# A change to a kernel

A Trainium2 kernel in Tile. Each change is traced through the code before it is run; then its result is given, and at the end why.

## The inputs

From the reference program:

~~~python
kernel_name = 'mk_gnn_preln_d1_gnn_r8_e49cb8'
_drawn_inputs = setup_inputs
def setup_inputs(seed: int=0):
    np.random.seed(seed)
    _w = jnp.asarray
    def _rec_inputs():
        import jax
        import jax.numpy as jnp
        _gk = jax.random.key(seed)
        x = -0.0003713 + 1 * jax.random.normal(jax.random.fold_in(_gk, 1), (6250, 256), jnp.float32)
        src = jax.random.randint(jax.random.fold_in(_gk, 2), (100000,), 0, 6250, jnp.int32)
        dst = jax.random.randint(jax.random.fold_in(_gk, 3), (100000,), 0, 6250, jnp.int32)
        _o = jnp.argsort(dst, stable=True)
        src = src[_o]
        dst = dst[_o]
        return (x, src, dst)
    x, src, dst = _rec_inputs()
    def _L0_gnn_setup():
        import jax, jax.numpy as jnp
        import numpy as np
        N = 6250
        E = 100000
        C = 256
        NOUT = 64
        NL = 4
        def _glorot(key, shape):
            fan_in, fan_out = (shape[-2], shape[-1])
            lim = np.sqrt(6.0 / (fan_in + fan_out)).astype(np.float32)
            return jax.random.uniform(key, shape, jnp.float32, -lim, lim)
        key = jax.random.key(seed)
        ks = jax.random.split(key, 16)
        inp = {'x': jax.random.normal(ks[0], (N, C), jnp.float32), 'src': jax.random.randint(ks[1], (E,), 0, N, jnp.int32), 'dst': jax.random.randint(ks[2], (E,), 0, N, jnp.int32), 'W1s': _glorot(ks[3], (NL - 1, C, C)), 'b1s': jax.random.normal(ks[4], (NL - 1, C), jnp.float32) * 0.01, 'W2s': _glorot(ks[5], (NL - 1, C, C)), 'b2s': jax.random.normal(ks[6], (NL - 1, C), jnp.float32) * 0.01, 'W3s': _glorot(ks[7], (NL - 1, C, C)), 'b3s': jax.random.normal(ks[8], (NL - 1, C), jnp.float32) * 0.01, 'cW1': _glorot(ks[9], (C, C)), 'cb1': jax.random.normal(ks[10], (C,), jnp.float32) * 0.01, 'cW2': _glorot(ks[11], (C, NOUT)), 'cb2': jax.random.normal(ks[12], (NOUT,), jnp.float32) * 0.01, 'cW3': _glorot(ks[13], (NOUT, C)), 'cb3': jax.random.normal(ks[14], (C,), jnp.float32) * 0.01}
        return inp
    _L0_gnn_all = _L0_gnn_setup()
    _L0_gnn_in = {k: v for k, v in _L0_gnn_all.items() if k in ('W1s', 'b1s', 'W2s', 'b2s', 'W3s', 'b3s', 'cW1', 'cb1', 'cW2', 'cb2', 'cW3', 'cb3')}
    del _L0_gnn_all
    return {'x': x, 'src': src, 'dst': dst, 'L0_gnn_W1s': _L0_gnn_in['W1s'], 'L0_gnn_b1s': _L0_gnn_in['b1s'], 'L0_gnn_W2s': _L0_gnn_in['W2s'], 'L0_gnn_b2s': _L0_gnn_in['b2s'], 'L0_gnn_W3s': _L0_gnn_in['W3s'], 'L0_gnn_b3s': _L0_gnn_in['b3s'], 'L0_gnn_cW1': _L0_gnn_in['cW1'], 'L0_gnn_cb1': _L0_gnn_in['cb1'], 'L0_gnn_cW2': _L0_gnn_in['cW2'], 'L0_gnn_cb2': _L0_gnn_in['cb2'], 'L0_gnn_cW3': _L0_gnn_in['cW3'], 'L0_gnn_cb3': _L0_gnn_in['cb3']}
def setup_inputs(seed=0):
    import zlib
    import numpy as np
    out = dict(_drawn_inputs(seed))
    spreads = {}
    factors = {'x': 36.531,
     'L0_gnn_b1s': 64.0,
     'L0_gnn_b2s': 39.015,
     'L0_gnn_b3s': 29.823,
     'L0_gnn_cb1': 200.0,
     'L0_gnn_cb2': 200.0,
     'L0_gnn_cb3': 200.0}
    for name, (base, spread) in spreads.items():
        noise = np.random.default_rng([zlib.crc32(name.encode()), seed]).standard_normal(out[name].shape)
        drawn = base * np.exp(spread * noise) if base else spread * noise
        out[name] = jnp.asarray(drawn.astype(out[name].dtype))
    for name, factor in factors.items():
        out[name] = (out[name] * factor).astype(out[name].dtype)
    return out
~~~

## The kernel

This version passes the check below. Parts that the changes do not touch are left out, as marked.

~~~python
import math
from contextlib import ExitStack
import concourse.bass as bass
import concourse.tile as tile
from concourse import mybir
from concourse.masks import make_identity
from concourse._compat import with_exitstack
F32 = mybir.dt.float32
I32 = mybir.dt.int32
U8 = mybir.dt.uint8
U16 = mybir.dt.uint16
F32R = mybir.dt.float32r
BF16 = mybir.dt.bfloat16
AF = mybir.ActivationFunctionType
OP = mybir.AluOpType
PSUM = bass.MemoryType.PSUM
DRAM = bass.MemoryType.DRAM
P = 128
def reach(edges, nodes, blocks, z=4.0):
    m, f, caps, d = blocks * P, 0.0, [], 0
    up, down = math.log(1.0 / nodes), math.log(1.0 - 1.0 / nodes)
    for d in range(64):
        f = min(1.0, f + math.exp(math.lgamma(edges + 1) - math.lgamma(d + 1)
                                  - math.lgamma(edges - d + 1) + d * up + (edges - d) * down))
        while len(caps) < blocks and m * f - z * math.sqrt(m * f * (1.0 - f)) >= P * (len(caps) + 1):
            caps.append(d)
# ... lines 27 to 48 left out
):
    nc = tc.nc
    N, C = x.shape
    (E,) = src.shape
    NLAYER = W1s.shape[0]
    NOUT = cW2.shape[1]
    EPS = 1e-5
    KC = C // P
# ... lines 57 to 64 left out
    GN = 4
# ... lines 66 to 81 left out
    slots = dram.tile([P * NSLOT, 1], I32, name="slots")
# ... lines 83 to 85 left out
    def rows_io(ap, t0, n, sb, load):
        whole = n if t0 + n < NT or LAST == P else n - 1
        got = []
        if whole:
            d = ap[t0 * P:(t0 + whole) * P, :].rearrange("(t p) c -> p t c", p=P)
            s = sb[:, :whole, :]
            got.append(nc.sync.dma_start(out=s if load else d, in_=d if load else s))
        if whole < n:
            d = ap[(t0 + whole) * P:N, :]
            s = sb[:LAST, whole, :]
            got.append(nc.sync.dma_start(out=s if load else d, in_=d if load else s))
        return got
    def load_x(pool, t0, n):
        xt = pool.tile([P, GN, C], F32, name="xt", bufs=3)
        if t0 + n == NT and LAST < P:
            nc.vector.memset(xt[:, n - 1, :], 0.0)
        rows_io(x, t0, n, xt, True)
        return xt
    acc3 = acc.rearrange("p (t c) -> p t c", c=C)
    def norm_relu(pool):
        for t0, n in groups:
            xt = load_x(pool, t0, n)
            for i in range(n):
                stats = pool.tile([P, nc.vector.BN_STATS_DIM], F32, name="stats")
                nc.vector.bn_stats(stats, xt[:, i, :])
# ... lines 111 to 117 left out
                nc.vector.tensor_scalar(h, xt[:, i, :], mv[:, 0:1], rstd[:, 0:1],
# ... lines 119 to 121 left out
    with tc.tile_pool(name="prep", bufs=1) as prep, tc.tile_pool(
# ... lines 123 to 125 left out
    ) as pps, tc.tile_pool(name="prep_ps1", bufs=1, space=PSUM) as pps1:
# ... lines 127 to 160 left out
        before = prep.tile([P, P], F32, name="before")
        nc.vector.tensor_scalar(before, before_i, 0.0, None, op0=OP.is_gt)
# ... lines 163 to 175 left out
        tiles = prep.tile([P, NB], F32, name="tiles")
# ... lines 177 to 183 left out
        nc.tensor.matmul(prior, before, cnt, start=True, stop=True)
# ... lines 185 to 194 left out
        first = prep.tile([P, 1], F32, name="first")
        nc.vector.tensor_copy(first[:NB], start_t[:NB])
        begun = prep.tile([P, NSLOT], F32, name="begun")
        nc.vector.tensor_scalar(begun[:NT], iota_t[:NT], first[:NT, 0:1], None, op0=OP.is_ge)
        for s in range(0, NSLOT, 512):
            w = min(512, NSLOT - s)
            row = pps1.tile([1, 512], F32, name="row")
            nc.tensor.matmul(row[:, :w], ones[:NT, :1], begun[:NT, s:s + w], start=True, stop=True)
            nc.vector.tensor_scalar(off[:, s:s + w], row[:, :w], -1.0, float(C),
# ... lines 204 to 211 left out
        slot = prep.tile([P, EC], I32, name="slot")
# ... lines 213 to 215 left out
        nc.vector.tensor_scalar(slot, slot, 7, None, op0=OP.arith_shift_right)
        addr = prep.tile([P, EC], I32, name="addr")
        nc.vector.scalar_tensor_tensor(addr, lane, float(NSLOT), slot, op0=OP.mult, op1=OP.add)
        scatters = []
        for c in range(EC):
# ... lines 221 to 228 left out
            scatters.append(st.ins)
        norm_relu(norm)
        held = prep.tile([P, NSLOT], I32, name="held")
        ld = nc.sync.dma_start(out=held, in_=slots.rearrange("(p t) one -> p (t one)", p=P))
        for st in scatters:
            tc.add_manual_dep(
                ld.ins, st.name,
                mybir.DependencyInfo(mybir.DependencyClass.Sync, mybir.DependencyReason.DATA),
                reason="the scatters don't wait for each other",
            )
        nc.vector.tensor_scalar(idx, held, 7, None, op0=OP.arith_shift_right)
# ... lines 240 to 242 left out
    wpool = ctx.enter_context(tc.tile_pool(name="weights", bufs=1))
# ... lines 244 to 261 left out
    for l in range(NLAYER):
        layers.append((
# ... lines 264 to 271 left out
    work = ctx.enter_context(tc.tile_pool(name="work", bufs=2))
# ... lines 273 to 276 left out
    def aggregate(table):
        rows, hot, at = {}, {}, {}
# ... lines 279 to 286 left out
        with tc.manual_schedule(engines={mybir.EngineType.DVE}):
            for j in range(AHEAD):
                ready(j)
            for j in range(NTILE):
                if j % GR == 0:
                    _, at = nc.values_load_multi_w_load_instructions(
# ... lines 293 to 312 left out
    def mlp(weights, mid, table):
        w1, b1, w2, b2, w3, b3 = weights
        for t0, n in groups:
# ... lines 316 to 325 left out
            if table is None:
                xt = load_x(work, t0, n)
                nc.gpsimd.tensor_tensor(xt[:, :n, :], xt[:, :n, :],
                                        b3[:, None, :].to_broadcast([P, n, C]), OP.add)
                o = work.tile([P, GN, C], F32, name="o")
            for i in range(0, n, 2):
                m = min(2, n - i)
                ps = ps_m.tile([P, 2, C], F32, name="ps")
                for q in range(m):
                    cols = slice((i + q) * P, (i + q + 1) * P)
                    if table is None:
                        nc.tensor.matmul(ps[:, q, :], h2[:mid, 0, cols], w3, start=True, stop=True)
                    else:
                        for c in range(KC):
                            nc.tensor.matmul(ps[:, q, :], h2[:, c, cols], w3[:, c, :],
                                             start=(c == 0), stop=(c == KC - 1))
                if table is None:
                    nc.vector.tensor_tensor(o[:, i:i + m, :], ps[:, :m, :], xt[:, i:i + m, :], OP.add)
                else:
                    nc.vector.tensor_tensor(acc3[:, t0 + i:t0 + i + m, :], ps[:, :m, :],
                                            b3[:, None, :].to_broadcast([P, m, C]), OP.add)
# ... lines 347 to 384 left out
):
    nc = tc.nc
    N, C = x.shape
    (E,) = src.shape
    NLAYER = W1s.shape[0]
    NOUT = cW2.shape[1]
    EPS = 1e-5
    KC = C // P
# ... lines 393 to 396 left out
    GSUB = 64 // GD
# ... lines 398 to 401 left out
    W = 512
# ... lines 403 to 424 left out
    KS = [sum(n for _, n in g) for g in nodes_of]
# ... lines 426 to 469 left out
    mats = [dram.tile([P, n, NT * P], U8, name=f"mat{p}")
            for p, n in enumerate([4] * (BUILT // 4) + [BUILT % 4] * (BUILT % 4 > 0))]
    def rows_io(ap, t0, n, sb, load):
        whole = n if t0 + n < NT or LAST == P else n - 1
        got = []
        if whole:
            d = ap[t0 * P:(t0 + whole) * P, :].rearrange("(t p) c -> p t c", p=P)
            s = sb[:, :whole, :]
            got.append(nc.sync.dma_start(out=s if load else d, in_=d if load else s))
        if whole < n:
            for r0, r1 in ((0, LAST // 16 * 16), (LAST // 16 * 16, LAST)):
                d = ap[(t0 + whole) * P + r0:(t0 + whole) * P + r1, :]
                s = sb[r0:r1, whole, :]
                got.append(nc.sync.dma_start(out=s if load else d, in_=d if load else s))
# ... lines 484 to 492 left out
    def wrote(key, ins, scattered=False):
        for name, alone in written.setdefault(key, []):
            if scattered or alone:
                tc.declare_no_dep(ins.ins, name, reason="each row is written once")
        written[key].append((ins.ins.name, scattered))
# ... lines 498 to 506 left out
    def load_w(name, ap, pool, queue, **kw):
        k = ap.shape[0] // P
        w = pool.tile([P, k, ap.shape[1]], F32, name=name, **kw)
        queue.dma_start(out=w, in_=ap.rearrange("(k p) n -> p k n", p=P))
# ... lines 511 to 533 left out
    def fused(pool, w3_aps, w1_aps):
        loaded = []
        def load(l):
            if l < NLAYER:
                loaded.append((load_w("w3", w3_aps[l], pool, nc.scalar, bufs=2),
# ... lines 539 to 542 left out
        for l in range(NLAYER):
            w3, w1 = loaded[l]
            w3t = pool.tile([P, KC, C], F32, name="w3t", bufs=1)
            for k in range(KC):
                ps = ps_m.tile([P, W], F32, name="ps")
                for i in range(KC):
                    nc.tensor.transpose(ps[:, i * P:(i + 1) * P], w3[:, i, k * P:(k + 1) * P],
# ... lines 550 to 552 left out
            nc.gpsimd.tensor_copy(b3b, b3[l][:, :, None].to_broadcast([P, KC, P]))
# ... lines 554 to 566 left out
    def after(ins, reason, what=None):
# ... lines 568 to 575 left out
    def ask(n):
        for _ in range(min(n, len(asks))):
# ... lines 578 to 583 left out
    def look(pool):
        firsts_i = pool.tile([1, EB], I32, name="near_i", bufs=1)
        with nc.allow_non_contiguous_dma(reason="each tile's first destination"):
            nc.sync.dma_start(out=firsts_i, in_=bass.AP(tensor=dst.tensor, offset=dst.offset,
                                                        ap=[[0, 1], [P, EB]]))
        FAR = 1 << 20
# ... lines 590 to 625 left out
        at = pool.tile([P, 1], F32, name="at_f", bufs=1)
# ... lines 627 to 660 left out
        first = pool.tile([P, GSUB + 1], F32, name="first", bufs=1)
        nc.vector.tensor_scalar(first[:NSUB], less[:NSUB], at[:NSUB, 0:1], None, op0=OP.add)
        starts = pool.tile([NSUB, GSUB], I32, name="starts", bufs=1)
        nc.vector.tensor_scalar(starts, first[:NSUB, :GSUB], float(E - P), None, op0=OP.min)
        wd = pool.tile([P, GSUB, P], I32, name="wd", bufs=1)
        for q in range(GSUB):
            asks.append((wd[:NSUB, q, :], starts[:, q:q + 1]))
# ... lines 668 to 670 left out
        nc.vector.tensor_copy(whole[:NSUB], first[:NSUB, 0:1].to_broadcast([NSUB, P]))
# ... lines 672 to 676 left out
        for q0 in range(0, GSUB, H):
# ... lines 678 to 684 left out
            nc.vector.tensor_tensor(r[:NSUB], hi[:NSUB],
                                    node[:NSUB, cut, None].to_broadcast([NSUB, H, P]), OP.subtract)
# ... lines 687 to 725 left out
        nc.vector.scalar_tensor_tensor(wrong[:NSUB, 2:3], first[:NSUB, GSUB:], float(E),
# ... lines 727 to 745 left out
    def ranking(pool):
# ... lines 747 to 750 left out
        nc.gpsimd.tensor_copy(what[:, :, 0], place[:, 0:1].to_broadcast([P, NS]))
# ... lines 752 to 759 left out
        row = pool.tile([P, 2], F32, name="row", bufs=1)
        nc.vector.memset(row[:, 0:1], 0.0)
        for t in range(1, GD):
            nc.vector.tensor_scalar(row[:, 1:2], place, float(SUB * t), float(P - 1), op0=OP.is_ge,
                                    op1=OP.mult)
            nc.vector.tensor_tensor(row[:, 0:1], row[:, 0:1], row[:, 1:2], OP.add)
        nc.vector.tensor_scalar(row[:, 1:2], row[:, 0:1], 0.0, None, op0=OP.is_gt)
# ... lines 767 to 769 left out
        nc.vector.tensor_scalar(lag, lag, row[:, 0:1], None, op0=OP.add)
        this = pool.tile([P, P], F32, name="f", bufs=1)
        nc.vector.tensor_scalar(this, lag, 0.0, None, op0=OP.is_equal)
        nc.vector.tensor_scalar(lag, lag, -1.0, row[:, 1:2], op0=OP.is_equal, op1=OP.mult)
# ... lines 774 to 802 left out
        for d in range(2):
            hot = pool.tile([P, D2, NS], BF16, name=("f", "hi")[d], bufs=1)
            nc.vector.tensor_tensor(hot, deg[:, None, :].to_broadcast([P, D2, NS]),
                                    colf[:, d * D2:(d + 1) * D2, None].to_broadcast([P, D2, NS]),
                                    OP.is_equal)
            hots.append(hot)
# ... lines 809 to 811 left out
        at = pool.tile([P, NS], I32, name="at_i", bufs=1)
# ... lines 813 to 815 left out
        last = pool.tile([P, 1], F32, name="at_f", bufs=1)
        runs, pss = [], []
        def counts(d):
            for left in (one_b, upon):
# ... lines 820 to 822 left out
                pss.append(ps)
        counts(0)
        yield
        for d in range(2):
            run = pool.tile([P, D2, NS], F32, name=("rel", "near")[d], bufs=1)
            runs.append(run)
            flat = run.rearrange("p d g -> p (d g)")
            nc.vector.tensor_tensor_scan(flat, one_f[:, 0:1].to_broadcast([P, D2 * NS]),
                                         pss[2 * d][:, :D2 * NS], 0.0 if d == 0 else last[:, 0:1],
                                         op0=OP.mult, op1=OP.add)
            if d == 0:
                nc.vector.tensor_copy(last, flat[:, D2 * NS - 1:])
# ... lines 835 to 854 left out
    def normed(pool, ps_t, ps_z):
# ... lines 856 to 862 left out
        def load(t0):
# ... lines 864 to 867 left out
            for got in rows_io(x, t0, n, xs[t0], True):
                if t0 == 2 * G:
                    after(got, "the near edges come first", landed)
        def moments(s):
# ... lines 872 to 878 left out
            if (i0 + n) % G == 0 or i0 + n == NT:
# ... lines 880 to 883 left out
                stds.append((s, t0, m, std))
        def settle(s):
            while stds and stds[0][0] <= s:
                _, t0, m, std = stds.pop(0)
# ... lines 888 to 957 left out
    with tc.manual_schedule():
        with tc.tile_pool(name="prep", bufs=2) as prep, tc.tile_pool(
            name="ps_t", bufs=2, space=PSUM
        ) as ps_t, tc.tile_pool(name="ps_z", bufs=2, space=PSUM) as ps_z:
# ... lines 962 to 994 left out
            for h, _ in enumerate(rows, 4 * NLAYER):
# ... lines 996 to 1005 left out
        work = ctx.enter_context(tc.tile_pool(name="work", bufs=1))
        mat = {}
        weights = {}
        def load_weights(l):
            w2 = load_w("w2", W2s[l] if l < NLAYER else cW2, work, nc.sync)
            if l < NLAYER:
                w3 = work.tile([P, KC + 1, C], F32, name="w3")
                nc.sync.dma_start(out=w3.rearrange("p k c -> p (k c)"), in_=w31d[l])
            else:
                w3 = late.tile([2 * NOUT, C], F32, name="cw3", bufs=1)
                for o in (0, NOUT):
                    nc.sync.dma_start(out=w3[o:o + NOUT], in_=cW3)
                row = late.tile([P, C], F32, name="cb3r", bufs=1)
                nc.sync.dma_start(out=row, in_=bass.AP(tensor=cb3.tensor, offset=cb3.offset,
                                                       ap=[[0, P], [1, C]]))
                w3 = (w3, row)
            weights[l] = w2, w3
        batches = []
        for slot in range(BUILT):
# ... lines 1025 to 1027 left out
            if slot == TOP:
                batches.append((slot, None, 1, GSUB - BATCH))
        hot = {}
        pairs = {}
        def pair(hots, k):
            if k < len(batches):
                slot, s, half, q0 = batches[k]
                if s is None:
                    pairs[slot, 2] = hots.tile([P, 3, BATCH, 2], BF16, name="more", bufs=1)
                    nc.vector.tensor_copy(pairs[slot, 2], extra[:, :, :, None].to_broadcast(
                        [P, 3, BATCH, 2]))
                elif q0 == 0:
                    pairs[slot, half] = hots.tile([P, 3, GSUB, 2], BF16, name="pairs", bufs=3)
                    nc.scalar.copy(pairs[slot, half],
                                   clT[:, :, :, s, None].to_broadcast([P, 3, GSUB, 2]))
        def compare(o, values, which, op):
# ... lines 1044 to 1048 left out
            else:
                values = values.rearrange("p (n t) -> p n t", t=2)[:, None, :, :].to_broadcast(shape)
            nc.vector.tensor_tensor(o, values, which[:, :, None, :].to_broadcast(shape), op)
# ... lines 1052 to 1057 left out
        def low_hot(hots, k):
            if k < len(batches):
# ... lines 1060 to 1063 left out
                hot[k].append(lo)
# ... lines 1065 to 1073 left out
        def build(hots, ats, ps_b):
# ... lines 1075 to 1079 left out
            for k, (slot, s, half, q0) in enumerate(batches):
                if half == 0 and q0 == 0:
                    at = own_at[0] = ats.tile([P, NT, P], U8, name="at", bufs=2)
                more = k + 1 < len(batches) and batches[k + 1][1] is None
                sets = [hot.pop(k)] if held is None else [held, hot.pop(k)]
# ... lines 1085 to 1089 left out
                if more:
                    held = sets[0]
# ... lines 1092 to 1094 left out
                for m in range(BATCH):
                    for i, (hi, lo) in enumerate(sets):
                        mm = nc.tensor.matmul(bp[:, m * HW:(m + 1) * HW], lo[:, m, :], hi[:, m, :],
                                              start=(i == 0), stop=(i == len(sets) - 1))
                passed(SLOW if now[0] < PRE else BUILD * len(sets), mm)
# ... lines 1100 to 1123 left out
            at = chunks.tile([P, 4, CH * P], U8, name="at", bufs=5)
# ... lines 1125 to 1131 left out
        due, jobs, now, free = [], [], [0], [0]
        def later(n, fn):
            due.append((now[0] + n, fn))
        def job(first, last, fn):
            jobs.append((now[0] + first, now[0] + last, fn))
        queue = []
        def step(visit):
            g = queue[0]
            first, last = g["first"], g["last"]
            if now[0] < max(first, free[0]) or not (
                    visit or last <= now[0] or any(o["hurry"] for o in queue)):
                return
            g["steps"].pop(0)()
            free[0] = now[0] + (2 if g["hurry"] else 4)
            if g["steps"]:
                g["first"], g["last"] = now[0] + g["far"], now[0] + g["far"] + SPAN
            else:
                queue.pop(0)
        def tick(layer):
            now[0] += 1
            run = [f for t, f in due if t <= now[0]]
            due[:] = [(t, f) for t, f in due if t > now[0]]
# ... lines 1154 to 1156 left out
            for task in list(jobs):
                first, last, fn = task
                if first <= now[0] and (visit or last <= now[0]):
                    jobs.remove(task)
                    fn()
            if queue:
# ... lines 1163 to 1167 left out
        def split(j, m, z):
            nc.scalar.copy(XY[:, j:j + m, :C], z[:, :m, :])
            later(1, lambda: nc.vector.tensor_tensor(XY[:, j:j + m, C:], z[:, :m, :],
                                                     XY[:, j:j + m, :C].bitcast(F32), OP.subtract))
        def reload(l, j):
            if (l, j) in used and (l, j) in kept and l < NLAYER:
                wanted.append((l, j))
                bring()
        def bring():
            while wanted and lent[0] < BACK:
# ... lines 1178 to 1187 left out
                        for name in spread.get(l, ()):
                            tc.declare_no_dep(g.ins, name, reason="other rows are read")
                        waits(g, lies[l, j], "these rows were stored before")
                def back(j=j, z=z):
                    split(j, 1, z)
                    later(1, given)
                later(5, back)
        def given():
            lent[0] -= 1
            bring()
        first_x = {}
        def ask_first():
            assert not lent[0] and not wanted
            b0, n = panels[NLAYER][-1]
            for kind, b in [("s", 0)] + seq[b0:b0 + n]:
                z = first_x[kind, b] = work.tile([P, 1, C], F32, name="back", bufs=BACK)
                if kind == "s":
                    got = nc.gpsimd.indirect_dma_start(
                        out=z[:, 0, :], out_offset=None, in_=x[:, :],
                        in_offset=bass.IndirectOffsetOnAxis(ap=ids[:, b:b + 1], axis=0))
                    after(got, "rows are asked for evenly over a layer")
                else:
                    rows_io(x, b, 1, z, True)
                later(12, lambda z=z: nc.vector.tensor_tensor(
                    z[:, 0, :], z[:, 0, :], weights[NLAYER][1][1], OP.add))
        def mlp(l, blocks, h1, hurry, far):
            n = len(blocks)
            w = n * P
            end = l == NLAYER
            soon = 1 if hurry else 2
            h2, xts = [], []
            key = f"table{l + 1}"
            def runs_of(i, m):
                part = [(i + q, 1, *blocks[i + q]) for q in range(m)]
                if m == 2 and part[0][2] == "u" and part[1][2:] == ("u", part[0][3] + 1):
                    return [(i, 2, "u", part[0][3])]
                return part
            def second(i):
                if i == 0:
                    h2.append(work.tile([P, KC, W], F32, name="h2"))
                ps = ps_m.tile([P, W], F32, name="ps")
                for c in range(KC):
                    mm = nc.tensor.matmul(ps[:, :w], weights[l][0][:, c, i * P:(i + 1) * P],
                                          h1[:, c, :w], start=(c == 0), stop=(c == KC - 1))
                    passed(w * FULL32, mm)
                later(soon, lambda: nc.scalar.activation(h2[0][:, i, :w], ps[:, :w], AF.Relu,
                                                         bias=b2[l][:, i:i + 1]))
            front = -(-n // 2)
            def head_second():
                h2.append(work.tile([P, KC, W], F32, name="h2"))
                ps = ps_m.tile([P, W], F32, name="ps")
                halves = [(o, f, m) for o, f, m in ((0, 0, front), (NOUT, front, n - front)) if m]
                for c in range(KC):
                    for o, f, m in halves:
                        mm = nc.tensor.matmul(ps[o:o + NOUT, :m * P], weights[l][0][:, c, :],
                                              h1[:, c, f * P:(f + m) * P], start=(c == 0),
                                              stop=(c == KC - 1))
                    passed(front * P * FULL32, mm)
                def act():
                    for p1, c0, c1 in ((P, 0, n - front), (NOUT, n - front, front)):
                        if c1 > c0:
                            nc.scalar.activation(h2[0][:p1, 0, c0 * P:c1 * P],
                                                 ps[:p1, c0 * P:c1 * P], AF.Relu,
                                                 bias=b2[l][:p1, 0:1])
                later(soon, act)
            def head_rows():
                if hurry:
                    return
                for o, f, m in ((0, 0, front), (NOUT, front, n - front)):
                    if not m:
                        continue
                    xt = late.tile([P, 2, C], F32, name="xt", bufs=4)
                    for i, k, kind, b in runs_of(f, m):
                        if kind == "s":
                            got = nc.gpsimd.indirect_dma_start(
                                out=xt[:, i - f, :], out_offset=None, in_=x[:, :],
                                in_offset=bass.IndirectOffsetOnAxis(ap=ids[:, b:b + 1], axis=0))
                            after(got, "rows are asked for evenly over a layer")
                        else:
                            if b + k == NT and LAST < P:
# ... lines 1268 to 1282 stand in the diff
                        if q < m:
                            mm = nc.tensor.matmul(ps[:, q * C:(q + 1) * C],
                                                  h2[0][o:o + NOUT, 0, q * P:(q + 1) * P],
                                                  w3[o:o + NOUT, :], start=True, stop=True)
                    passed(C * FULL32, mm)
                def give(f, m, z):
                    for i, k, kind, b in runs_of(f, m):
                        if kind == "s":
                            place_rows("out", out[:, :], b, z[:, i - f, :])
                        else:
                            for got in rows_io(out, b, k, z[:, i - f:i - f + k, :], False):
                                wrote("out", got)
                def ended(f, m, ps, z, xt):
                    if not hurry:
                        nc.vector.tensor_tensor(z[:, :m, :],
                                                ps[:, :m * C].rearrange("p (q c) -> p q c", c=C),
                                                xt[:, :m, :], OP.add)
                        return
                    for q in range(m):
                        nc.vector.tensor_tensor(z[:, q, :], ps[:, q * C:(q + 1) * C],
                                                first_x[blocks[f + q]][:, 0, :], OP.add)
                for k, ((o, f, m), ps) in enumerate(zip(sets, pss)):
                    z = work.tile([P, 2, C], F32, name="zz", bufs=3)
                    xt = None if hurry else xts[k]
                    later(soon, lambda f=f, m=m, ps=ps, z=z, xt=xt: ended(f, m, ps, z, xt))
                    later(soon + 1, lambda f=f, m=m, z=z: give(f, m, z))
            def third(i):
                m = min(2, n - i)
                w3 = weights[l][1]
                ps = ps_m.tile([P, W], F32, name="ps")
                for q in range(m):
                    nodes = slice((i + q) * P, (i + q + 1) * P)
                    o = ps[:, q * C:(q + 1) * C]
                    for c in range(KC):
                        mm = nc.tensor.matmul(o, h2[0][:, c, nodes], w3[:, c, :],
                                              start=(c == 0), stop=(c == KC - 1))
                    passed(KC * C * FULL32, mm)
                v = ps[:, :m * C].rearrange("p (q c) -> p q c", c=C)
                z = work.tile([P, 2, C], F32, name="zz", bufs=3)
                later(soon, lambda: nc.vector.tensor_tensor(
                    z[:, :m, :], v, w3[:, KC:, :].to_broadcast([P, m, C]), OP.add))
                def store():
                    for i0, k, kind, b in runs_of(i, m):
                        rows = z[:, i0 - i:i0 - i + k, :]
                        if kind == "s":
                            place_rows(key, tables[l + 1][:, :], b, rows[:, 0, :])
                            spread.setdefault(l, []).append(written[key][-1][0])
                            if b < KS[l + 1]:
                                nc.sync.dma_start(out=owns[l + 1][b * P:(b + 1) * P, :],
                                                  in_=rows[:, 0, :])
                            placed[l] += 1
                            fresh = range(NS) if placed[l] == NS else ()
                        else:
                            got = rows_io(tables[l + 1], b, k, rows, False)
                            for g in got:
                                wrote(key, g)
                            fresh = range(b, b + k)
                            lies.update({(l, j): [g.ins.name for g in got] for j in fresh})
                        kept.update((l, j) for j in fresh)
                        if kind == "u" and all((l, j) in used for j in fresh):
                            split(b, k, rows)
                        else:
                            for j in fresh:
                                reload(l, j)
                    stored[l] += m
                    if stored[l] == NT:
                        layers[l + 1].begin()
                        later(1, lambda: load_weights(l + 1))
                later(2 * soon - 1, store)
            def seconds():
                passed(BURST)
                if end:
                    head_rows()
                    head_second()
                    return
                for i in range(KC):
                    second(i)
            def thirds():
                passed(BURST)
                if end:
                    head_third()
                    return
# ... lines 1365 to 1373 stand in the diff
                self.first, self.turn = None, None
                self.blocks = [(b, n, i) for b, n in nodes_of[l] for i in range(n)]
                self.order, self.acts, self.upto = [], [], []
                for g, (b, _, i) in enumerate(self.blocks):
                    k, r = len(self.order), caps[b + i] + (l == 0)
                    self.order += [(g, c) for c in range(r)]
                    self.acts += [(k + min(c + 2, r) - 1, self.pair, (g, c, r))
                                  for c in range(0, r, 2)]
                    self.acts.append((k + r - 1, self.whole, (g, r)))
                    self.upto.append(len(self.order))
                self.rows, self.own = {}, {}
            def ready(self):
                if self.first is None or not self.acts:
                    return False
                return now[0] >= ends[self.l] - 2 or clock[0] >= self.first + self.acts[0][0] * self.pace
            def meets(self):
                return False
            def begin(self):
                self.first = clock[0] + LAG
                self.pace = (begun[self.l] + work_of(self.l) - CLOSE - self.first) / len(self.order)
            def flow(self):
                if self.first is not None:
                    self.send(int((clock[0] - self.first + LAG) / self.pace) + 1)
            def send(self, upto):
                if self.l == 0:
                    upto = min(upto, self.upto[self.listed - 1])
                while self.sent < min(upto, len(self.order)):
                    g, c = self.order[self.sent]
                    b = self.blocks[g][0] + self.blocks[g][2]
                    if c % 2 == 0:
                        t = gath.tile([P, 2, C], F32, name="rows")
                    else:
                        t = self.rows[g, c - 1]
                    self.rows[g, c] = t
                    if c < caps[b]:
                        o = starts_of[b] + c
                        at = idxN[:, o:o + 1]
                    else:
                        at = ids[:, b:b + 1]
                    got = nc.gpsimd.indirect_dma_start(
                        out=t[:, c % 2, :], out_offset=None, in_=tables[self.l][:, :],
                        in_offset=bass.IndirectOffsetOnAxis(ap=at, axis=0),
                    )
                    if self.sent == 0 and self.l:
                        waits(got, [name for name, _ in written[f"table{self.l}"]], "rows are placed one by one")
                    after(got, "rows are asked for evenly over a layer")
                    placing[0] = False
                    self.sent += 1
            def advance(self):
                if self.first is None:
                    return
                self.flow()
                while self.ready():
                    k, fn, args = self.acts[0]
                    if self.l == 0 and args[0] >= self.listed:
                        return
                    self.acts.pop(0)
                    self.send(k + 1)
                    fn(*args)
            def fetch_own(self, g):
                if self.l and g < len(self.blocks):
                    b = self.blocks[g][0] + self.blocks[g][2]
                    self.own[g] = work.tile([P, C], F32, name="u", bufs=2)
                    nc.sync.dma_start(out=self.own[g], in_=owns[self.l][b * P:(b + 1) * P, :])
            def pair(self, g, c, r):
                rows = self.rows.pop((g, c))
                if c == 0:
                    nc.scalar.copy(sums, rows.rearrange("p h c -> p (h c)"))
                    if g == 0:
                        self.fetch_own(0)
                elif c + 1 < r:
                    nc.vector.tensor_tensor(sums, sums, rows.rearrange("p h c -> p (h c)"), OP.add)
                else:
                    nc.vector.tensor_tensor(sums[:, :C], sums[:, :C], rows[:, 0, :], OP.add)
                if c == 4:
                    if self.turn in jobs:
                        jobs.remove(self.turn)
                        self.turn[2]()
                    self.fetch_own(g + 1)
            def whole(self, g, r):
# ... lines 1454 to 1463 left out
            def finish(self, b, n, g, u):
                def turn():
# ... lines 1466 to 1480 left out
                    if g == n - 1:
                        mlp(self.l, [("s", b + q) for q in range(n)], h1, b == 0, far)
                far = FAR - 2 if b == self.blocks[-2][0] else FAR
                if b == 0:
                    later(2, turn)
                else:
                    job(far - 4, far - 4 + SPAN, turn)
                    self.turn = jobs[-1]
        def listed(pool, ps_b):
            pieces, G4 = [], NS // 6
            for g0 in range(0, NS, G4):
                lane = pool.tile([P, G4, P], BF16, name="lane", bufs=2)
                nc.vector.tensor_tensor(lane, lanes[:, None, :].to_broadcast([P, G4, P]),
                                        goal[:, 0, g0:g0 + G4, None].to_broadcast([P, G4, P]),
                                        OP.is_equal)
                block = pool.tile([P, G4, NS], BF16, name="block", bufs=2)
                nc.vector.tensor_tensor(block, lanes[:, None, :NS].to_broadcast([P, G4, NS]),
                                        goal[:, 1, g0:g0 + G4, None].to_broadcast([P, G4, NS]),
# ... lines 1499 to 1501 left out
                nc.vector.tensor_tensor(moved, block[:, :, None, :].to_broadcast(shape),
                                        what[:, g0:g0 + G4, :, None].to_broadcast(shape), OP.mult)
                pieces.append((g0, lane, moved))
                for _ in range(3 if g0 == 0 else 2):
# ... lines 1506 to 1517 left out
            at = pool.tile([P, NS], I32, name="at")
# ... lines 1519 to 1534 left out
            for _ in range(7):
                yield
            for b0, n in nodes_of[0]:
                r, o = wide_of[b0], starts_of[b0]
                shape = [P, n, r]
                some = pool.tile(shape, F32, name="some", bufs=1)
                nc.vector.tensor_tensor(some, colf[:, None, :r].to_broadcast(shape),
                                        got[:, 2, b0:b0 + n, None].to_broadcast(shape), OP.is_lt)
# ... lines 1543 to 1550 left out
                for _ in range(5):
# ... lines 1552 to 1563 left out
            nc.vector.tensor_copy(extra[:, 1], spot[:, 4:5].to_broadcast([P, BATCH]))
# ... lines 1565 to 1581 left out
            for j, b in enumerate(high):
# ... lines 1583 to 1585 left out
                for _ in range(4):
                    yield
            for _ in range(4):
                yield
            for b in high:
                cuts = [(0, SLOTS - 1, 0)] + [(SLOTS - 1, SLOTS, SLOTS)] * (b == NS - 1)
                m = sum(n for _, n, _ in cuts)
# ... lines 1593 to 1596 left out
                far = both[:, 2]
                nc.vector.tensor_scalar(far[:, :m], colf[:, :m], got[:, 2, b:b + 1], 1024.0,
                                        op0=OP.is_ge, op1=OP.mult)
                for e, n, o in cuts:
                    nc.vector.scalar_tensor_tensor(both[:, 1, o:o + n], hi[:, e:e + n], float(-P),
                                                   edges[:, e:e + n], op0=OP.mult, op1=OP.add)
                    nc.vector.tensor_tensor(both[:, 0, o:o + n], hi[:, e:e + n], far[:, e:e + n],
# ... lines 1604 to 1624 left out
                nc.vector.tensor_copy(weigh[:, :, c:c + 2],
                                      spot[:, 4:5, None].to_broadcast([P, GSUB, 2]))
# ... lines 1627 to 1634 left out
        last = [len(panels[l]) - 1 for l in range(NLAYER + 1)]
        units = [(0, -1, j) for j in range(PRE)] + [
            (l, p, j) for l in range(NLAYER + 1) for p in range(last[l] + 1) for j in range(NT)]
# ... lines 1638 to 1640 left out
        FAR, SPAN = 7, 6
        ends = [PRE + NT * sum(k + 1 for k in last[:l + 1]) for l in range(NLAYER + 1)]
        layers = [ByNode(l) for l in range(NLAYER + 1)]
        ready, ring = [PRE], {}
        def work_of(l):
            t = sum(n for _, n in panels[l]) * P * NT * 2 * KC * COLS
# ... lines 1647 to 1649 left out
            t += 2 * (len(nodes_of[l]) + last[l]) * BURST
# ... lines 1651 to 1682 left out
        def product(l, p, ps_a, beside):
# ... lines 1684 to 1688 left out
            agg = [ps_a.tile([P, W], F32, name="agg") for _ in range(KC)]
            for i, j in enumerate(ORDER):
                u = now[0]
# ... lines 1692 to 1709 left out
                if p == last[l]:
# ... lines 1711 to 1713 left out
            hurry = p == last[l]
            for c in range(KC):
                if hurry and c:
# ... lines 1717 to 1721 left out
            mlp(l, seq[b0:b0 + n], h1, hurry, FAR)
# ... lines 1723 to 1728 left out
        for p in range(last[0] + 1):
            u1, g1 = p * NT + NT - 2 * CH - 3, total if p == last[0] else yields(
                sum(n for _, n in early[:p + 2]))
# ... lines 1732 to 1734 left out
        goals = goals + [total] * (NT * (last[0] + 1) - u0)
# ... lines 1736 to 1743 left out
        ) as ps_a, tc.tile_pool(name="ps_b", bufs=2, space=PSUM) as ps_b:
# ... lines 1745 to 1747 left out
            while now[0] < PRE:
# ... lines 1749 to 1754 left out
                    at = chunks.tile([P, 4, CH * P], U8, name="at", bufs=5)
                    nc.sync.dma_start(out=at[:, :FIRST - 1, :], in_=mats[0][:, :FIRST - 1, :CH * P])
                if built[0] == UNITS * FIRST:
                    mat[0, 0] = [(at[:, :FIRST - 1, j * P:(j + 1) * P], own_at[0][:, j, :])
                                 for j in range(CH)]
                    for _ in range(2):
                        fetch(0, 0)
            for p in range(last[0] + 1):
# ... lines 1763 to 1765 left out
        late = ctx.enter_context(tc.tile_pool(name="late", bufs=1))
# ... lines 1767 to 1769 left out
        for l in range(1, NLAYER + 1):
            for p in range(last[l] + 1):
                product(l, p, ps_a, None)
        while due or jobs or queue:
            tick(layers[NLAYER])
            layers[NLAYER].advance()
    given_out.extend(name for name, _ in written["out"])
# ... lines 1777 to 1810 left out
def kernel(**inputs):
# ... lines 1812 to 1816 left out
    for name in _INS:
        a = _np.ascontiguousarray(inputs[name])
        arrays[f"in_{name}_dram"] = a
        args.append(nc.dram_tensor(f"in_{name}_dram", a.shape, mybir.dt.from_np(a.dtype), kind="ExternalInput").ap())
    shape, dtype = _OUT
    args.append(nc.dram_tensor("out_0_dram", shape, mybir.dt.from_np(_np.dtype(dtype)), kind="ExternalOutput").ap())
# ... lines 1823 to 1826 left out
~~~

## The check

Each version is built for the chip and then run in the instruction-level simulator with its race detector on. The run must end, and the outputs must be finite and agree with the reference within bounds. A version can fail by a data race, a semaphore race, a deadlock, NaN or inf, wrong values, a read of memory that it has not written, or a refusal by the build. The simulator fills memory that was never written with NaN and refuses most reads of bytes that still belong to an earlier tile. Tile gives a tile its slot at its first write; tiles of one tag take their slots in the order in which the code first writes them, while other ready work may be reordered; a deadlock over slots is found when the kernel is built. The race detector takes semaphore waits and drains, with what follows from them, as order. Queue order serves between TensorE's matmuls and transposes, except in the row-tile case below; on another engine it does not order a compute instruction's write after an earlier compute instruction's read, whatever the distance. It also counts as data races, when nothing orders them, two engines on one PSUM bank and 32-partition quadrant, reads included; two matmuls from different row tiles of one tiling mode into one bank and quadrant; and two Pool instructions in which different Q7 cores both read or both write the same 16 partitions, the cores being counted from each operand's start partition. A wait on an engine's compute instruction covers its earlier compute instructions. Most reads of SBUF or PSUM bytes last written under another tensor's name are refused, padding included.

## Change 1, to the kernel above

~~~diff
--- before.py
+++ after.py
@@ -1268,15 +1268,14 @@
                                 nc.vector.memset(xt[:, i - f + k - 1, :], 0.0)
                             rows_io(x, b, k, xt[:, i - f:i - f + k, :], True)
                     xts.append(xt)
+                    later(far - 1, lambda xt=xt, m=m: nc.vector.tensor_tensor(
+                        xt[:, :m, :], xt[:, :m, :],
+                        weights[l][1][1][:, None, :].to_broadcast([P, m, C]), OP.add))
             def head_third():
-                w3, row = weights[l][1]
+                w3 = weights[l][1][0]
                 sets = [(o, f, m) for o, f, m in ((0, 0, front), (NOUT, front, n - front)) if m]
                 pss = []
-                for k, (o, f, m) in enumerate(sets):
-                    if not hurry:
-                        xt = xts[k]
-                        nc.vector.tensor_tensor(xt[:, :m, :], xt[:, :m, :],
-                                                row[:, None, :].to_broadcast([P, m, C]), OP.add)
+                for _ in sets:
                     pss.append(ps_m.tile([P, W], F32, name="ps"))
                 for q in range(front):
                     for (o, f, m), ps in zip(sets, pss):
@@ -1365,9 +1364,9 @@
                 for i in range(0, n, 2):
                     third(i)
             wait = 1 if hurry else far - 2
-            queue.append(dict(steps=[seconds, thirds], first=now[0] + wait,
-                              last=now[0] + wait + (0 if hurry else SPAN),
-                              far=2 if hurry else far, hurry=hurry))
+            queue.insert(0 if hurry and end else len(queue), dict(
+                steps=[seconds, thirds], first=now[0] + wait,
+                last=now[0] + wait + (0 if hurry else SPAN), far=2 if hurry else far, hurry=hurry))
         class ByNode:
             def __init__(self, l):
                 self.l, self.sent, self.listed = l, 0, 0
~~~

### Trace

1. The diff, hunk by hunk.
   - Hunk 1a: `head_rows` now queues `later(far - 1, ...)`, a VectorE add of the `cb3` row into `xt` (pool `late`, tag `xt`, bufs=4), in place, SBUF only.
   - Hunk 1b: `head_third` loses that add. `w3` becomes `weights[l][1][0]`, and the PSUM tiles `ps` are taken in `for _ in sets`.
   - Hunk 2: the queue entry of `mlp` goes to index 0 when `hurry and end`, otherwise to the end. This touches the issue order of `seconds` and `thirds`, and with it the tags `h2` (pool `work`, bufs=1), `ps` and `zz` (bufs=3).

2. Names and shapes of hunk 1. `load_weights(NLAYER)` stores `(w3, row)` as the second member of `weights[l]`. So `weights[l][1][0]` is the [2*NOUT, C] = [128, 256] tile, and `weights[l][1][1]` is `row`, [128, 256]. The broadcast `[:, None, :]` to [P, m, 256] matches `xt[:, :m, :]` with m of 1 or 2. Output and first input are the same whole range and both inputs start at partition 0, so the quadrant hazard that the Trainium skill describes for two SBUF inputs (VectorE page) does not arise.

3. Does the lambda capture the right tile? `xt=xt, m=m` are bound as defaults. `l` is the argument of `mlp` and does not change. The inner loop over `runs_of` rebinds `i, k, kind, b`, none of which the lambda uses. `hurry` returns before the loop, so no add is queued for first-row panels; those get the row through `ask_first` after 12 ticks. No block receives the bias twice or misses it.

4. Is the add traced before `ended` reads `xt`? Take `seconds` at tick s. `step` then sets `g["first"] = now[0] + g["far"]`, which is s + far for a non-hurry entry. The add is due at s + far - 1. With far = 7 that is s+6 against `thirds` at s+7 or later; with far = 5 it is s+4 against s+5. `ended` follows `thirds` by `soon` = 2. A front insertion can only delay `thirds` further. The DMA loads and the memset were traced at s, before the add. The order load, add, read holds, and the tile framework supplies the waits.

5. Are all rows of `xt` written where the add reads them? The add covers [:, :m, :]. `runs_of(f, m)` covers m blocks; an "s" block is a 128-row gather; a short last block has a `memset` first. The old add covered the same range of the same tile. Nothing unwritten is read.

6. `head_third` PSUM. `sets` has one or two entries, and one `ps` is taken for each, as before. The matmul lines that follow use `h2[0][o:o + NOUT, ...]` and `w3[o:o + NOUT, :]`, with row tiles at partitions 0 and 64 writing different PSUM tiles. That keeps two row tiles out of one bank.

7. Now the queue. Entries carry two steps, and `step` serves only `queue[0]`. Before the change a new entry went to the back, so the `thirds` of an entry always preceded the `seconds` of the next. With `insert(0, ...)`, can a hurry entry get in front of an entry whose `seconds` has run and whose `thirds` has not? Nothing in the insertion looks at how many steps the front entry has left, so the code allows it. The question is what follows, and when it happens.

8. What follows. Call the started entry A and the hurry entry B. A's `head_second` did `h2.append(work.tile([P, KC, W], F32, name="h2"))`, and `act` wrote it. The pool is `tile_pool(name="work", bufs=1)` and this tag has no `bufs` of its own, so there is one slot. A's `thirds` still has to read `h2[0]`. B's `seconds` appends a new `h2`, and B's `act`, one tick later, is its first write.
   That write needs A's slot, whose release waits for A's `thirds` matmuls. B stays at the front with `first` = now + 2, and its own `thirds` is traced next, reading B's `h2`. Only then does A's `thirds` come. On TensorE, whose order `manual_schedule()` holds, A's matmuls stand behind B's, B's wait for B's `act`, and B's `act` waits for A's matmuls. This is a closed cycle, found at build.

9. When can it happen? Which entries are hurry in the last layer: the block-0 group (`b == 0` in `finish`) and the last dense panel (`p == last[l]`). `ask_first` makes rows only for `("s", 0)` and the last panel, so the block-0 group has one block.
   The group before it uses far = FAR - 2 = 5. Let its last `whole` be at t0. Its `turn` job is due by t0+7, or is forced at `c == 4` of block 0. The entry's `seconds` may run 3 to 9 ticks later, and its `thirds` 5 to 11 ticks after that. By the `last` ticks the course is turn t0+7, seconds t0+16, thirds t0+27.

10. Block 0 is inserted 2 ticks after its own last `whole`. Its length is `caps[0]` gathers at `pace`. `reach` appends d in rising order, so `caps[0]` is the smallest cap, for about 16 edges per node plausibly near 9. Gathers are spread over the whole layer, so about one per tick is a reasonable rate. That puts the insertion near t0+11, and a slower rate would put it inside the window up to t0+27 in which A may be half done. `CLOSE`, `LAG`, the caps and the `visit` condition are left out, so the exact tick cannot be fixed.

11. The second pair: the last dense panel against block 0. `ready` forces block 0's acts by `ends[l] - 2`, and the turn 2 ticks later may enqueue it as late as `ends`. If block 0 is enqueued at T, its `seconds` runs at T+1 and its `thirds` at T+3 at the earliest. A dense entry inserted after tick T+1 or T+2 gets in front of a half-done entry and closes the same cycle. If it comes at T, both are unstarted and the swap does no harm; from T+3 on, block 0 is gone.

12. Dense panel `last - 1` against `last`: they are NT = 49 ticks apart, while the non-hurry entry needs at most about 11 + 13 ticks plus queueing. It is finished by then.

13. Other effects of the swap if both entries are unstarted: A's `h1` is read later than before, but B's `h1` was already traced. `out` rows are distinct per block, and `wrote` works for any order. Nothing else closes a cycle.

14. Weighing. Hunk 1 is sound by steps 2 to 6. Hunk 2 drops the rule that made one `h2` slot enough, and nothing checks for a half-done front entry. A rate somewhat slower than estimated would put the block-0 insertion inside the open window of the previous group, so the forecast is a slot deadlock at build. The doubt is the unprinted pacing: should the previous group's `thirds` always be done by then, the version would pass.

Verdict before the run: it deadlocks (chance of passing: 42 in 100).

### Result

The version deadlocked.

~~~text
DeadlockException: Deadlock detected!
Tile h2_21970 (needed by I-21981, InstActivation from kernel.py::1249) is waiting for a slot of tag 'h2' (without tag= or offset=, a tile's tag is its name) of pool 'work' (bufs=1); all of that tag's slots are held by h2_21936.
If the tiles on a line above must be live at the same time, raise bufs= for their tag or give some of them another tag.
  line 1822, in kernel: with tile.TileContext(nc) as tc:
~~~

## Trying a fix

Step 8 found it: h2_21936 is the started entry's `h2`, holding the one slot of tag 'h2' in pool 'work' (bufs=1); I-21981, the activation in `act`, first writes h2_21970, the inserted entry's. The insertion must pass only ordinary entries that have not started.

~~~diff
--- before.py
+++ after.py
@@ -1365,5 +1365,6 @@
                     third(i)
             wait = 1 if hurry else far - 2
-            queue.insert(0 if hurry and end else len(queue), dict(
+            ahead = sum(g["hurry"] or len(g["steps"]) < 2 for g in queue)
+            queue.insert(ahead if hurry and end else len(queue), dict(
                 steps=[seconds, thirds], first=now[0] + wait,
                 last=now[0] + wait + (0 if hurry else SPAN), far=2 if hurry else far, hurry=hurry))
~~~

Only the front entry can be half done, and it now keeps its place, so its `thirds` is traced before the next `h2` is written. Hurry entries keep their own order and still pass unstarted ordinary ones. The new risk is there: the tile `h1` of a passed entry is read later, and its slot count is not printed. With too few slots the passing entry would deadlock on `h1`. Few entries should queue at once, so a pass is likely. Chance of passing: 83 in 100.

The patched version passed the check.

The pass confirms that keeping a started entry in front removes the cycle, with hurry entries still allowed to pass unstarted ordinary ones. The patch cures the fault for the check. It gives up one part of the change: a hurry entry no longer passes another hurry entry. The forecast guessed at the unprinted slot count of `h1`; the pass shows no deadlock there, but not how often an unstarted entry was passed. The patched version was not run on a chip.

## Why change 1 failed

The rule that decides: with one slot for `h2`, the `thirds` matmuls that read a started entry's `h2` must stand on TensorE before any matmul that waits for the next entry's first write of `h2`. It follows from `bufs=1` and from TensorE's fixed order under `manual_schedule()`.

Before the change, `queue.append` together with `step`, which serves only `queue[0]`, kept a started entry in front until it was done. The message does not say which pair of entries met.

On a chip. The build stops while the instructions are being ordered, so no program exists and nothing reaches a chip.

The trace in hindsight. The forecast was right, and step 8 decided it. Step 10 was a guess: "plausibly near 9" and "about one per tick" rest on left-out lines. Step 13's claim that nothing else closes a cycle also rests on left-out lines, since the slots of `h1` are not printed; the patched version still lets an entry pass an unstarted one, and no cycle showed. The result settles the doubt of step 14, whether a half-done entry is really overtaken, but not which pair of steps 9 to 11 it was. The early add of the `cb3` row from hunk 1 stays in the patched version, whose pass agrees with steps 2 to 5.

To carry over. When a change lets a job jump a queue of multi-step jobs, check whether the front job may already be between its steps, and whether the tile it holds there has a spare slot for the newcomer.
